# A change to a kernel

A Trainium2 kernel in Tile for eight cores. Each change is traced through the code before it is run; then its result is given, and at the end why.

## The inputs

From the reference program:

~~~python
kernel_name = 'mk_flamingo_gated_d1_seqx_r4_cf25af'
~~~

The reference program's inputs, by name, type and shape, before any split over the cores:

~~~text
x: bfloat16 [16, 512, 256]
ctx_512: bfloat16 [16, 1601, 128]
g_xattn: bfloat16 [1]
g_ffn: bfloat16 [1]
L0_xattn_Wk: bfloat16 [256, 256]
L0_xattn_bk: bfloat16 [256]
L0_xattn_Wq: bfloat16 [256, 256]
L0_xattn_bq: bfloat16 [256]
L0_xattn_Wv: bfloat16 [256, 256]
L0_xattn_bv: bfloat16 [256]
L0_xattn_Wck: bfloat16 [128, 256]
L0_xattn_bck: bfloat16 [256]
L0_xattn_Wcq: bfloat16 [256, 256]
L0_xattn_bcq: bfloat16 [256]
L0_xattn_Wcv: bfloat16 [128, 256]
L0_xattn_bcv: bfloat16 [256]
L0_xattn_Wp: bfloat16 [256, 256]
L0_xattn_bp: bfloat16 [256]
L0_ffn_Wg: bfloat16 [256, 32]
L0_ffn_W1: bfloat16 [32, 256, 128]
L0_ffn_W2: bfloat16 [32, 128, 256]
L0_ffn_W3: bfloat16 [32, 256, 128]
L0_ffn_Ws1: bfloat16 [256, 256]
L0_ffn_Ws2: bfloat16 [256, 256]
L0_ffn_Ws3: bfloat16 [256, 256]
~~~

## The kernel

This version passes the check below. Parts that the changes do not touch are left out, as marked.

~~~python
import concourse.bass as bass
import concourse.tile as tile
from concourse import mybir
from concourse.masks import make_identity
from concourse.kernels.custom_comms.mesh import tile_mesh_allgather_device
F32 = mybir.dt.float32
BF = mybir.dt.bfloat16
I32 = mybir.dt.int32
AF = mybir.ActivationFunctionType
OP = mybir.AluOpType
AX = mybir.AxisListType
PSUM = bass.MemoryType.PSUM
DRAM = bass.MemoryType.DRAM
ET = mybir.EngineType
T, D, NKC, CC, H, E, HID = 512, 256, 1601, 128, 16, 32, 128
NKT = 13
REM = NKC - 12 * 128
TINY = 2.0**-43
BLOCKS = [(0, 0, 256), (0, 256, 256), (1, 0, 256), (1, 256, 128), (1, 384, 128)]
GROUPS = [list(range(8))]
def input_shard_spec():
    return {}
class Unit:
    lag = [1.0]
    def __init__(self, gen, now):
        self.gen, self.done = gen, False
        self.now = now
        self.step(now)
    def step(self, now):
        try:
            r = next(self.gen)
            self.cost, self.ready, self.hold = r[0], now + r[1] * self.lag[0], len(r) > 2
        except StopIteration:
            self.done = True
class Metered:
    def __init__(self, eng):
        self.eng, self.ns = eng, 0.0
    def __getattr__(self, name):
        f = getattr(self.eng, name)
        def call(*args, **kw):
            n = 1
            for d in kw.get("out", args[0] if args else None).shape[1:]:
                n *= d
            self.ns += 130 + 0.85 * n
            return f(*args, **kw)
        return call
def careful(tc, ins, out):
    nc = tc.nc
    V, S, G, PE = nc.vector, nc.scalar, nc.gpsimd, nc.tensor
    CAP = 4 * 16 * T * 4 // E
    with (
        tc.tile_pool(name="f_c", bufs=1) as cp,
        tc.tile_pool(name="f_b", bufs=1) as bp,
        tc.tile_pool(name="f_w", bufs=2) as wk,
        tc.tile_pool(name="f_pS", bufs=1, space=PSUM) as pS,
        tc.tile_pool(name="f_pM", bufs=2, space=PSUM) as pM,
        tc.tile_pool(name="f_pA", bufs=1, space=PSUM) as pA,
    ):
        def ps(dt=F32):
            return pM.tile([128, 512] if dt == F32 else [128, 1024], dt, name="fm", tag="fm")[:]
        w = {}
        for nm in ("Wk", "Wq", "Wcq", "Wv", "Wck", "Wcv"):
            a = ins["L0_xattn_" + nm]
            w[nm] = cp.tile([128, a.shape[0] // 128, D], BF, name="f" + nm)
            nc.sync.dma_start(out=w[nm][:], in_=a.rearrange("(p c) f -> p c f", p=128))
        wp = cp.tile([128, 2, D], BF, name="fWp")
        nc.sync.dma_start(out=wp[:], in_=ins["L0_xattn_Wp"].rearrange("(c p) f -> p c f", p=128))
        wg = cp.tile([128, 2, E], BF, name="fWg")
        nc.sync.dma_start(out=wg[:], in_=ins["L0_ffn_Wg"].rearrange("(p c) e -> p c e", p=128))
        w1 = cp.tile([128, E + 2, 2, HID], BF, name="fw1")
        w3 = cp.tile([128, E + 2, 2, HID], BF, name="fw3")
        w2 = cp.tile([128, E + 2, D], BF, name="fw2")
# ... lines 73 to 80 left out
        rows = cp.tile([128, 7, D], BF, name="frows")
        for i, nm in enumerate(("bq", "bk", "bcq", "bck", "bv", "bcv", "bp")):
            nc.sync.dma_start(out=rows[:, i, :], in_=ins["L0_xattn_" + nm].rearrange("(o f) -> o f", o=1).broadcast_to([128, D]))
        gx = cp.tile([128, 2], BF, name="fgx")
        nc.sync.dma_start(out=gx[:, 0:1], in_=ins["g_xattn"].rearrange("(o f) -> o f", o=1).broadcast_to([128, 1]))
        nc.sync.dma_start(out=gx[:, 1:2], in_=ins["g_ffn"].rearrange("(o f) -> o f", o=1).broadcast_to([128, 1]))
        tg = cp.tile([128, 2], F32, name="ftg")
        S.activation(tg[:], gx[:], AF.Tanh)
        ident = cp.tile([128, 128], BF, name="fid")
        make_identity(nc, ident[:])
        ones = cp.tile([128, 128], BF, name="fones")
        V.memset(ones[:], 1.0)
        before = cp.tile([128, 128], BF, name="fbefore")
        V.memset(before[:], 1.0)
        G.affine_select(out=before[:], in_=before[:], pattern=[[1, 128]], compare_op=OP.is_gt, fill=0.0, base=0, channel_multiplier=-1)
        neg = cp.tile([128, 4, T], F32, name="fneg")
# ... lines 97 to 99 left out
        hr = cp.tile([128, 4, 2, 16], BF, name="fhr")
        V.memset(hr[:], 0.0)
        V.memset(hr[:, :, 0, :], 1.0)
        half = cp.tile([128, 2], F32, name="fhalf")
# ... lines 104 to 107 left out
        bias = cp.tile([128, 2, 4], F32, name="fbias")
# ... lines 109 to 113 left out
        bvs = cp.tile([128, D], F32, name="fbvs")
        V.tensor_tensor(bvs[:], rows[:, 4, :], rows[:, 5, :], op=OP.add)
        bpg = cp.tile([128, D], F32, name="fbpg")
        V.tensor_scalar(bpg[:], rows[:, 6, :], tg[:, 0:1], None, op0=OP.mult)
        eps = cp.tile([128, 1], F32, name="feps")
        V.memset(eps[:], 1e-5)
        run = cp.tile([128, E], F32, name="frun")
        V.memset(run[:], 0.0)
        def norm(dst, src):
            st = wk.tile([128, 6], F32, name="fst")
            mv = wk.tile([128, 2], F32, name="fmv")
            sd = wk.tile([128, 1], F32, name="fsd")
            V.bn_stats(st[:], src)
            V.bn_aggr(mv[:], st[:])
            S.activation(sd[:], mv[:, 1:2], AF.Sqrt, bias=eps[:])
            V.reciprocal(sd[:], sd[:])
            V.tensor_scalar(dst, src, mv[:, 0:1], sd[:], op0=OP.subtract, op1=OP.mult)
        with tc.For_i(0, 16, name="f_batch") as b:
            x = bp.tile([128, 4, D], BF, name="fx")
            nc.sync.dma_start(out=x[:], in_=ins["x"][bass.ds(b, 1)].rearrange("o (t p) d -> p (o t) d", p=128))
            cx = bp.tile([128, NKT, CC], BF, name="fcx")
# ... lines 135 to 138 left out
            xT = bp.tile([128, 2, T], BF, name="fxT")
            for t in range(4):
                xn = wk.tile([128, D], BF, name="fxn")
# ... lines 142 to 146 left out
            cT = bp.tile([128, NKT * 128], BF, name="fcT")
# ... lines 148 to 151 left out
            kT = bp.tile([128, 2, T], BF, name="fkT")
            qT = bp.tile([128, 2, 4, T], BF, name="fqT")
            kcT = bp.tile([128, 2, NKT * 128], BF, name="fkcT")
            vS = bp.tile([128, 4, D], BF, name="fvS")
            vC = bp.tile([128, NKT, D], BF, name="fvC")
            for g in range(2):
                gs = slice(g * 128, g * 128 + 128)
                for nm, bi in (("Wk", 1), ("Wq", 0), ("Wcq", 2)):
# ... lines 160 to 162 left out
                    if nm == "Wk":
                        V.tensor_scalar(kT[:, g, :], mt, bias[:, g, 1:2], None, op0=OP.add)
                    else:
                        for s in range(2):
                            V.tensor_scalar(qT[:, bi // 2, 2 * g + s, :], mt, bias[:, g, bi : bi + 1], half[:, s : s + 1], op0=OP.add, op1=OP.mult)
                for k0 in range(0, NKT, 4):
                    n = min(4, NKT - k0) * 128
                    mt = ps()
                    PE.matmul(mt[:, 0:n], w["Wck"][:, 0, gs], cT[:, k0 * 128 : k0 * 128 + n], start=True, stop=True)
                    V.tensor_scalar(kcT[:, g, k0 * 128 : k0 * 128 + n], mt[:, 0:n], bias[:, g, 3:4], None, op0=OP.add)
            for t in range(4):
                mt = ps()
# ... lines 175 to 181 left out
            with tc.For_i(0, 4, name="f_tile") as t:
                yb = wk.tile([128, D], F32, name="fyb")
                qt = wk.tile([128, 2, 4, 128], BF, name="fqt")
                for sc in range(2):
                    V.tensor_copy(qt[:, sc], qT[:, sc, :, bass.ds(t * 128, 128)])
                for hd in range(H):
# ... lines 188 to 190 left out
                    for sc, kk, vv, nk in ((0, kT, vS, T), (1, kcT, vC, NKC)):
                        sp = pS.tile([128, 2048], F32, name="fS")
# ... lines 193 to 196 left out
                        if sc == 0:
                            sm = wk.tile([128, T], F32, name="fsm")
                            V.tensor_tensor(sm[:], src, neg[:, bass.ds(t, 1), :].rearrange("p o k -> p (o k)"), op=OP.add)
                            src = sm[:]
                        mx = wk.tile([128, 2], F32, name="fmx")
                        V.tensor_reduce(mx[:, 0:1], src, axis=AX.X, op=OP.max)
                        V.tensor_scalar(mx[:, 0:1], mx[:, 0:1], -0.25, None, op0=OP.mult)
                        P = wk.tile([128, NKT * 128], BF, name="fP")
                        if sc:
# ... lines 206 to 209 left out
                        PT = wk.tile([128, NKT, 128], BF, name="fPT")
# ... lines 211 to 216 left out
                        y = pA.tile([128, 16], F32, name="fy")
# ... lines 218 to 220 left out
                yh = wk.tile([128, D], BF, name="fyh")
# ... lines 222 to 225 left out
                yT = wk.tile([128, 2, 128], BF, name="fyT")
# ... lines 227 to 230 left out
                x2 = wk.tile([128, D], F32, name="fx2")
                V.scalar_tensor_tensor(x2[:], mt[:, 0:D], tg[:, 0:1], bpg[:], op0=OP.mult, op1=OP.add)
                V.tensor_tensor(x2[:], x2[:], x[:, bass.ds(t, 1), :].rearrange("p o d -> p (o d)"), op=OP.add)
                xn = wk.tile([128, D], BF, name="fxn2")
# ... lines 235 to 238 left out
                xT2 = wk.tile([128, 2, 128], BF, name="fxT2")
# ... lines 240 to 243 left out
                lg = wk.tile([128, E], F32, name="flg")
                V.tensor_copy(lg[:], mt[:, 0:E])
                mx = wk.tile([128, 8], F32, name="fmx8")
                V.max(mx[:], lg[:])
                ng = wk.tile([128, 2], F32, name="fng")
                V.tensor_scalar(ng[:, 0:1], mx[:, 0:1], -1.0, None, op0=OP.mult)
                ex = wk.tile([128, E], F32, name="fex")
                S.activation(ex[:], lg[:], AF.Exp, bias=ng[:, 0:1], accum_out=ng[:, 1:2])
                V.reciprocal(ng[:, 1:2], ng[:, 1:2])
                V.tensor_copy(mx[:, 4:8], mx[:, 0:1].broadcast_to([128, 4]))
                rp = wk.tile([128, E], F32, name="frp")
                V.match_replace(rp[:], mx[:], lg[:], 3.0e38)
                mk = wk.tile([128, E], BF, name="fmk")
# ... lines 257 to 260 left out
                rr = wk.tile([128, E], F32, name="frr")
# ... lines 262 to 264 left out
                wv = wk.tile([128, E], F32, name="fwv")
                V.scalar_tensor_tensor(wv[:], ex[:], ng[:, 1:2], rr[:], op0=OP.mult, op1=OP.mult)
                ya = wk.tile([128, D], F32, name="fya")
                V.memset(ya[:], 0.0)
                for e in range(E + 2):
                    mt = ps()
# ... lines 271 to 273 left out
                    th = wk.tile([128, 128], F32, name="fth")
                    S.activation(th[:], mt[:, 0:128], AF.Tanh, scale=0.5)
                    u = wk.tile([128, 128], F32, name="fu")
                    V.scalar_tensor_tensor(u[:], th[:], 1.0, mt[:, 0:128], op0=OP.add, op1=OP.mult)
                    v = wk.tile([128, 128], BF, name="fv")
                    V.scalar_tensor_tensor(v[:], u[:], 0.5, mt[:, 128:256], op0=OP.mult, op1=OP.mult)
                    mo = ps()
                    PE.matmul(mo[:, 0:D], v[:], w2[:, e, :], start=True, stop=True)
                    V.scalar_tensor_tensor(ya[:], mo[:, 0:D], wv[:, e : e + 1] if e < E else 1.0, ya[:], op0=OP.mult, op1=OP.add)
                o = wk.tile([128, D], BF, name="fo")
                V.scalar_tensor_tensor(o[:], ya[:], tg[:, 1:2], x2[:], op0=OP.mult, op1=OP.add)
                nc.sync.dma_start(out=out[bass.ds(b, 1)].rearrange("o q d -> (o q) d")[bass.ds(t * 128, 128), :], in_=o[:])
def kernel(tc, ins, outs):
    with tc.tile_pool(name="flag", bufs=1) as fp:
        fine = fp.tile([1, 1], I32, name="fine")
        fast(tc, ins, outs, fine)
        ok = tc.nc.values_load(fine[0:1, 0:1], min_val=0, max_val=1)
        with tc.If(ok < 1):
            careful(tc, ins, outs[0])
def fast(tc, ins, outs, fine):
    nc = tc.nc
    V, S, G, PE = Metered(nc.vector), nc.scalar, nc.gpsimd, nc.tensor
# ... lines 296 to 298 left out
    with (
        tc.tile_pool(name="const", bufs=1) as cp,
        tc.tile_pool(name="work", bufs=2) as wk,
        tc.tile_pool(name="probs", bufs=6) as pp,
        tc.tile_pool(name="dram", bufs=5, space=DRAM) as dp,
        tc.tile_pool(name="psS", bufs=3, space=PSUM) as psS,
        tc.tile_pool(name="psA", bufs=1, space=PSUM) as psA,
        tc.tile_pool(name="psM", bufs=1, space=PSUM) as psM,
        tc.manual_schedule(engines={ET.PE, ET.Activation, ET.DVE}),
    ):
        wide = [True, 0]
        def misc(dt=F32):
            if wide[0]:
                wide[1] += 1
                if wide[1] % 3 or wide[0] == 2:
                    t = psS.tile([128, 1024] if dt == F32 else [128, 2048], dt, name="S", tag="S")
                    return t[:, 0 : 512 if dt == F32 else 1024]
            return psM.tile([128, 512] if dt == F32 else [128, 1024], dt, name="m", tag="m")[:]
        xt, cx = [], []
        for b in range(2):
            t = cp.tile([128, 4, D], BF, name=f"x{b}")
            xt.append(t)
            c = cp.tile([128, NKT, CC], BF, name=f"ctx{b}")
            V.memset(c[:, 12, :], 0.0)
            cx.append(c)
        def load_batch(b):
            src = ins["x"][bass.ds(pid * 2 + b, 1)].rearrange("o (t p) d -> p (o t) d", p=128)
            nc.sync.dma_start(out=xt[b][:, 0:2], in_=src[:, 0:2])
            nc.sync.dma_start(out=xt[b][:, 2:4], in_=src[:, 2:4])
            cs = ins["ctx_512"][bass.ds(pid * 2 + b, 1)]
            for k0, k1 in ((0, 4), (4, 12)):
                nc.sync.dma_start(out=cx[b][:, k0:k1, :], in_=cs[:, k0 * 128 : k1 * 128, :].rearrange("o (t p) d -> p (o t) d", p=128))
            nc.sync.dma_start(out=cx[b][0:REM, 12, :], in_=cs[:, 1536:NKC, :].rearrange("o p d -> p (o d)"))
        wraw = {}
        def load_w(nm, q):
            w = ins["L0_xattn_" + nm]
            t = cp.tile([128, w.shape[0] // 128, D], BF, name=nm + "r")
            q.dma_start(out=t[:], in_=w.rearrange("(p c) f -> p c f", p=128))
            wraw[nm] = t
        warm = cp.tile([128, 1], F32, name="warm")
        V.memset(warm[:], 0.0)
        S.activation(warm[:], warm[:], AF.Exp)
        brow = cp.tile([4, D], BF, name="brow")
        brow2 = cp.tile([2, D], BF, name="brow2")
        def load_b(i, nm, q):
            q.dma_start(out=(brow[i : i + 1, :] if i < 4 else brow2[i - 4 : i - 3, :]), in_=ins["L0_xattn_" + nm].rearrange("(o f) -> o f", o=1))
# ... lines 345 to 357 left out
        wp = cp.tile([128, 2, D], BF, name="wp")
        nc.sync.dma_start(out=wp[:], in_=ins["L0_xattn_Wp"].rearrange("(c p) f -> p c f", p=128))
        bpb = cp.tile([128, D], BF, name="bpb")
        nc.sync.dma_start(out=bpb[:], in_=ins["L0_xattn_bp"].rearrange("(o f) -> o f", o=1).broadcast_to([128, D]))
        gx = cp.tile([128, 2], BF, name="gx")
        nc.sync.dma_start(out=gx[:, 0:1], in_=ins["g_xattn"].rearrange("(o f) -> o f", o=1).broadcast_to([128, 1]))
        nc.sync.dma_start(out=gx[:, 1:2], in_=ins["g_ffn"].rearrange("(o f) -> o f", o=1).broadcast_to([128, 1]))
        wg = cp.tile([128, 2, E], BF, name="wg")
        nc.sync.dma_start(out=wg[:], in_=ins["L0_ffn_Wg"].rearrange("(p c) e -> p c e", p=128))
        load_batch(1)
        wall = cp.tile([128, E + 2, 3 * D], BF, name="wall")
# ... lines 369 to 379 left out
        ident = cp.tile([128, 128], BF, name="ident")
        make_identity(nc, ident[:])
        tri = cp.tile([128, 2, 128], BF, name="tri")
        G.memset(tri[:], 1.0)
        G.affine_select(out=tri[:], in_=tri[:], pattern=[[0, 2], [1, 128]], compare_op=OP.is_ge, fill=0.0, base=0, channel_multiplier=-1)
        tg = cp.tile([128, 2], F32, name="tg")
        bpg = cp.tile([128, D], F32, name="bpg")
        half = cp.tile([128, 2], F32, name="half")
        hr = cp.tile([128, 4, 2, 16], BF, name="hr")
# ... lines 389 to 394 left out
        halfb = cp.tile([128, 2], BF, name="halfb")
        V.tensor_copy(halfb[:], half[:])
        bias = cp.tile([128, 2, 6], F32, name="bias")
        bvs = cp.tile([128, 2], F32, name="bvs")
        mhalf = cp.tile([128, 4], F32, name="mhalf")
        G.memset(mhalf[:], -0.5)
        def make_bias():
            for g in range(2):
                mt = misc(BF)
                PE.transpose(mt[:, 0:4], brow[:, g * 128 : (g + 1) * 128], ident[0:4, 0:4])
                V.tensor_copy(bias[:, g, 0:4], mt[:, 0:4])
        def make_bvs():
            mt = misc(BF)
            for g in range(2):
                PE.transpose(mt[:, 2 * g : 2 * g + 2], brow2[:, g * 128 : (g + 1) * 128], ident[0:2, 0:2])
            V.tensor_copy(bias[:, :, 4:6], mt[:, 0:4].rearrange("p (g i) -> p g i", g=2))
            V.tensor_tensor(bvs[:], bias[:, :, 4], bias[:, :, 5], op=OP.add)
            V.tensor_scalar(bvs[:], bvs[:], 1.0 / TINY, None, op0=OP.mult)
        def ln_stats(src, mv, t):
            st = wk.tile([128, 6], F32, name="st", bufs=4)
            V.bn_stats(st[:], src)
            V.bn_aggr(mv[:, t, :], st[:])
        def rsqrt(mv, n, gap, newton=False):
            y = wk.tile([128, 4], F32, name="rsy")
            v = wk.tile([128, 4], F32, name="rsv")
            V.tensor_scalar(v[:, 0:n], mv[:, 0:n, 1], 1e-5, None, op0=OP.add)
            if newton:
                a = wk.tile([128, 4], F32, name="rsa")
# ... lines 423 to 433 left out
        def ln_apply(dst, src, mv, y, t):
            V.tensor_scalar(dst, src, mv[:, t, 0:1], y[:, t : t + 1], op0=OP.subtract, op1=OP.mult)
        kT, kcT, vS, vC, qT, qcT, vSf, vCf = {}, {}, {}, {}, {}, {}, {}, {}
        done = set()
        def project(b):
            mv = cp.tile([128, 4, 2], F32, name=f"mv{b}")
            xn = wk.tile([128, 4, D], BF, name="xna", bufs=1)
            xT = wk.tile([128, 2, T], BF, name="xT", bufs=1)
            kT[b] = cp.tile([128, 2, T], BF, name=f"kT{b}")
            qT[b] = cp.tile([128, 4, T], BF, name=f"qT{b}")
            qcT[b] = cp.tile([128, 4, T], BF, name=f"qcT{b}")
            kcT[b] = cp.tile([128, 2, NKT * 128], BF, name=f"kcT{b}")
            vSf[b] = cp.tile([128, 4 * H * 17 + 16], BF, name=f"vS{b}")
            vCf[b] = cp.tile([128, NKT * H * 17 + 16], BF, name=f"vC{b}")
# ... lines 448 to 455 left out
            def evac(X, dst, src, bi):
                if X is S:
                    S.activation(dst, src, AF.Identity, bias=bi)
                else:
                    X.tensor_scalar(dst, src, bi, None, op0=OP.add)
            def proj(nm, g, lo, hi):
                mt = misc()
                for c in range(2):
                    if c:
                        yield hi - lo, 0, 1
                    PE.matmul(mt[:, 0 : hi - lo], wraw[nm][:, c, g * 128 : (g + 1) * 128], xT[:, c, lo:hi], start=(c == 0), stop=(c == 1))
                return mt[:, 0 : hi - lo]
            def qp(dst, nm, bi, g, lo=0, hi=T):
                mt = yield from proj(nm, g, lo, hi)
                if b == 0:
                    for s_ in range(2):
                        V.tensor_scalar(dst[:, 2 * g + s_, lo:hi], mt, bias[:, g, bi : bi + 1], half[:, s_ : s_ + 1], op0=OP.add, op1=OP.mult)
                else:
                    q_ = wk.tile([128, T], BF, name="qraw", bufs=2)
                    V.tensor_scalar(q_[:, lo:hi], mt, bias[:, g, bi : bi + 1], None, op0=OP.add)
                    for s_ in range(2):
                        G.tensor_tensor(dst[:, 2 * g + s_, lo:hi], q_[:, lo:hi], halfb[:, s_ : s_ + 1].broadcast_to([128, hi - lo]), op=OP.mult)
                for t in range(lo, hi, 256):
                    done.add((nm, b, g, t // 256))
            def kp(g, lo=0, hi=T, X=V):
                mt = yield from proj("Wk", g, lo, hi)
                evac(X, kT[b][:, g, lo:hi], mt, bias[:, g, 1:2])
                for t in range(lo, hi, 256):
                    done.add(("Wk", b, g, t // 256))
            def vproj(t2):
                mt = misc()
                for t in range(2):
                    if t:
                        yield 512, 0, 1
                    for c in range(2):
                        PE.matmul(mt[:, t * 256 : t * 256 + 256], xT[:, c, (t2 * 2 + t) * 128 : (t2 * 2 + t + 1) * 128], wraw["Wv"][:, c, :], start=(c == 0), stop=(c == 1))
                V.tensor_copy(vS[b][:, t2 * 2 : t2 * 2 + 2, :, 0:16].rearrange("p t h d -> p (t h) d"), mt.rearrange("p (th d) -> p th d", d=16))
                done.add(("Wv", b, t2 * 2))
                done.add(("Wv", b, t2 * 2 + 1))
            ctxT = wk.tile([128, NKT * 128], BF, name="ctxT", bufs=1)
            def cT(k0, X=V):
                n = min(4, NKT - k0)
                mt = misc(BF)
                for k in range(n):
                    PE.transpose(mt[:, k * 128 : (k + 1) * 128], cx[b][:, k0 + k, :], ident[:])
                if X is S:
                    S.copy(ctxT[:, k0 * 128 : (k0 + n) * 128], mt[:, 0 : n * 128])
                else:
                    V.tensor_copy(ctxT[:, k0 * 128 : (k0 + n) * 128], mt[:, 0 : n * 128])
            def kc(g, k0):
                n = min(4, NKT - k0)
                mt = misc()
                PE.matmul(mt[:, 0 : n * 128], wraw["Wck"][:, 0, g * 128 : (g + 1) * 128], ctxT[:, k0 * 128 : (k0 + n) * 128], start=True, stop=True)
                evac(S if b == 0 and g == 0 and k0 <= 4 else V, kcT[b][:, g, k0 * 128 : (k0 + n) * 128], mt[:, 0 : n * 128], bias[:, g, 3:4])
                for k in range(k0, k0 + n):
                    done.add(("Wck", b, g, k))
            def vc(k0):
                n = min(2, NKT - k0)
                mt = misc()
                for k in range(n):
                    PE.matmul(mt[:, k * 256 : k * 256 + 256], ctxT[:, (k0 + k) * 128 : (k0 + k + 1) * 128], wraw["Wcv"][:, 0, :], start=True, stop=True)
                V.tensor_copy(vC[b][:, k0 : k0 + n, :, 0:16].rearrange("p t h d -> p (t h) d"), mt[:, 0 : n * 256].rearrange("p (th d) -> p th d", d=16))
                for k in range(k0, k0 + n):
                    done.add(("Wcv", b, k))
            def ctxpart():
                for k0 in range(0, NKT, 4):
                    yield 512, 0, 1
                    cT(k0)
                    yield 512, 700
                    kc(0, k0)
                    for k in range(k0, min(NKT, k0 + 4), 2):
                        yield 512, 700
                        vc(k)
            def norm(h, gap):
                tt = (2 * h, 2 * h + 1)
                for t in tt:
                    ln_stats(xt[b][:, t, :], mv, t)
                yield 0, 700
                mvh = mv[:, 2 * h : 2 * h + 2]
                y_ = yield from rsqrt(mvh, 2, gap)
                if b == 0 and h == 0:
                    cT(0, S)
                    cT(4, S)
                for t in tt:
                    ln_apply(xn[:, t, :], xt[b][:, t, :], mvh, y_, t - 2 * h)
            def xnT(h):
                mt = misc(BF)
                mv_ = mt[:, 0:512].rearrange("p (c t) -> p c t", c=2)
                for t in (2 * h, 2 * h + 1):
                    for c in range(2):
                        PE.transpose(mv_[:, c, (t - 2 * h) * 128 : (t - 2 * h + 1) * 128], xn[:, t, :].rearrange("p (d c) -> p c d", c=2)[:, c, :], ident[:])
                V.tensor_copy(xT[:, :, 256 * h : 256 * h + 256], mv_)
            def keys(g):
                for k0 in range(0, NKT, 4):
                    if g == 0 and not (b == 0 and k0 < 8):
                        yield 512, 0, 1
                        cT(k0)
                    yield 512, 700
                    kc(g, k0)
                    if g == 0:
                        for k in range(k0, min(NKT, k0 + 4), 2):
                            yield 512, 700
                            vc(k)
# ... lines 559 to 610 left out
        def add_unit(gen, prio=2):
            u = Unit(gen, now[0])
            u.prio = prio
            units.append(u)
            units.sort(key=lambda v: v.prio)
            return u
# ... lines 617 to 640 left out
        def need(key):
            u = proj_units[key[1]]
            while key not in done:
                for o in units:
                    while o.hold and not o.done and o is not u:
                        o.step(now[0])
                u.step(now[0])
                now[0] += 600
        steps, cur, w = [], [], 0
        for bi, (b, q0, Q) in enumerate(BLOCKS):
            for g in range(4):
                segs = [(0, kt, max(0, kt * 128 - q0)) for kt in range((q0 + Q) // 128)] + [(1, kt, 0) for kt in range(NKT)]
                for si, (sc, kt, lo) in enumerate(segs):
                    last = si == len(segs) - 1
                    while lo < Q:
                        n = min(Q - lo, 512 - w)
# ... lines 657 to 665 left out
        yqs = {}
        x2s = {}
        def normalise(bi, g, acc):
            b, q0, Q = BLOCKS[bi]
            n = Q // 128
            if g == 0:
                yqs[bi] = wk.tile([128, n, D], BF, name=f"yq{n}")
            rc = wk.tile([128, 2, 2, 4], F32, name="rc")
            V.reciprocal(rc[:, 0:n], acc[:, 0:n, :, :, 16])
            ty = wk.tile([128, 2, 2, 4, 16], F32, name="ty", bufs=1)
# ... lines 676 to 681 left out
        def emit_S(st):
            sp = [psS.tile([128, 1024], F32, name="S", tag="S")[:].rearrange("p (h q) -> p h q", h=2) for _ in range(2)]
# ... lines 684 to 694 left out
        def emit_exp(st, sp):
            W = st[-1][6] + st[-1][5]
            Ps = []
            for hp in range(2):
                P = pp.tile([128, 2, 512], BF, name="P")
                Ps.append(P)
                S.activation(P[:, :, 0:W], sp[hp][:, :, 0:W], AF.Exp, scale=0.25)
            for s in st:
                if s[7]:
                    for P in Ps:
                        (V if scattering else G).tensor_tensor(P[:, :, s[6] : s[6] + 128], P[:, :, s[6] : s[6] + 128], tri[:], op=OP.mult)
            return Ps
# ... lines 707 to 710 left out
        def emit_AV():
            while avq:
# ... lines 713 to 715 left out
                if first:
                    accs[0] = psA.tile([128, 2, 2, 4, 32], F32, name="acc")
# ... lines 718 to 724 left out
        mvall = cp.tile([128, 8, 2], F32, name="mvall")
        macc = cp.tile([128, E], F32, name="macc")
        G.memset(macc[:], 0.0)
        def post(bi):
# ... lines 729 to 731 left out
            xb = wk.tile([128, n, D], F32, name=f"xb{n}", bufs=1)
# ... lines 733 to 735 left out
            yT = wk.tile([128, 2, Q], BF, name=f"yT{n}", bufs=1)
# ... lines 737 to 740 left out
            for c in range(2):
                V.tensor_scalar(yT[:, c, :], mt[:, c * Q : (c + 1) * Q], bvs[:, c : c + 1], None, op0=OP.add)
            if bi == 0:
                V.tensor_scalar(wp[:], wp[:], TINY, None, op0=OP.mult)
            yield 512, 700
            x2 = cp.tile([128, n, D], F32, name=f"x2_{bi}")
            mt = misc()
            for t in range(n):
                if t:
                    yield 512, 0, 1
                for c in range(2):
                    PE.matmul(mt[:, t * D : (t + 1) * D], yT[:, c, t * 128 : (t + 1) * 128], wp[:, c, :], start=(c == 0), stop=(c == 1))
            V.scalar_tensor_tensor(x2[:], mt[:, 0 : n * D].rearrange("p (t d) -> p t d", d=D), tg[:, 0:1], xb[:], op0=OP.mult, op1=OP.add)
            yield 0, 1000
            mv = mvall[:, 2 * bi - (bi == 4) : 2 * bi - (bi == 4) + n]
            xn = wk.tile([128, n, D], BF, name=f"xnf{n}")
# ... lines 757 to 763 left out
            xT2 = cp.tile([128, 2, Q], BF, name=f"xT2_{bi}", tag="xT2" if n == 2 else f"xT2_{bi}")[:]
# ... lines 765 to 774 left out
            lg = wk.tile([128, n, E], F32, name=f"lg{n}")
            V.tensor_copy(lg[:], mt[:, 0 : n * E].rearrange("p (t e) -> p t e", e=E))
            mx = wk.tile([128, n, 8], F32, name=f"mx{n}")
            ng = wk.tile([128, n], F32, name=f"ng{n}")
            for t in range(n):
                V.max(mx[:, t, :], lg[:, t, :])
            late = wide[0] == 2
            V.tensor_scalar(ng[:], mx[:, :, 0], -0.5 if late else -1.0, None, op0=OP.mult)
            yield 0, 2000
            ex = wk.tile([128, n, E], F32, name=f"ex{n}")
            sm = wk.tile([128, n], F32, name=f"sm{n}")
            for t in range(n):
                if late:
                    S.activation(ex[:, t, :], lg[:, t, :], AF.Tanh, scale=0.5, bias=ng[:, t : t + 1])
                    dn = wk.tile([128, E], F32, name="rp")
# ... lines 790 to 794 left out
            wv = wk.tile([128, n, E], BF, name=f"wv{n}")
            rs = wk.tile([128, n], F32, name=f"rs{n}")
            V.reciprocal(rs[:], sm[:])
            yield 0, 600
            mk = wk.tile([128, n, E], BF, name=f"mk{n}")
            for t in range(n):
                yield 0, 300
                V.tensor_copy(mx[:, t, 4:8], mx[:, t, 0:1].broadcast_to([128, 4]))
                rp = wk.tile([128, E], F32, name="rp")
# ... lines 804 to 807 left out
            if n == 1:
                yield 128, 700 if bi < 4 else 2500
                wT = wk.tile([E, Q], BF, name="wT", bufs=1)
# ... lines 811 to 813 left out
                wd = dp.tile([E, Q], BF, name=f"wd{bi}", bufs=1)
# ... lines 815 to 817 left out
                if bi == 4:
                    yield 0, 2500
                x2s[bi] = (x2, xT2, wd)
                return
            x2s[bi] = (x2, xn, mk, wv)
            if bi == 1:
                add_unit(moe((0, 1)))
# ... lines 825 to 827 left out
            for s_ in range(2):
# ... lines 829 to 835 left out
                hs = wk.tile([128, 2, 2, 128], BF, name="hs", bufs=3)
                V.tensor_copy(hs[:].rearrange("p a b c -> p (a b c)"), hp)
                yield 0, 3000
                th = wk.tile([128, 256], BF, name="th", bufs=3)
# ... lines 840 to 842 left out
                u = wk.tile([128, 256], BF, name="u")
                V.scalar_tensor_tensor(u[:], th[:], 1.0, h1, op0=OP.add, op1=OP.mult)
                g_ = wk.tile([128, 256], BF, name="vsh")
# ... lines 846 to 849 left out
            for t in range(n):
                if t:
                    yield 512, 0, 1
                for s_ in range(2):
                    PE.matmul(ym[:, t * D : (t + 1) * D], gs[s_][:, t * 128 : (t + 1) * 128], w2[:, E + s_, :], start=(s_ == 0), stop=(s_ == 1))
            V.scalar_tensor_tensor(x2[:], ym.rearrange("p (t d) -> p t d", d=D), tg[:, 1:2], x2[:], op0=OP.mult, op1=OP.add)
        ones = cp.tile([128, 128], BF, name="ones")
        G.memset(ones[:], 1.0)
        before = cp.tile([128, 128], BF, name="before")
        G.memset(before[:], 1.0)
        G.affine_select(out=before[:], in_=before[:], pattern=[[1, 128]], compare_op=OP.is_gt, fill=0.0, base=0, channel_multiplier=-1)
        e64 = cp.tile([128, E], F32, name="e64")
        G.iota(e64[:], pattern=[[64, E]], base=1, channel_multiplier=0, allow_small_or_imprecise_dtypes=True)
        pio = cp.tile([128, 1], F32, name="pio")
        G.iota(pio[:], pattern=[[0, 1]], base=0, channel_multiplier=1, allow_small_or_imprecise_dtypes=True)
        zrow = cp.tile([128, D], BF, name="zrow")
        ones_e = cp.tile([128, E], F32, name="ones_e")
        G.memset(ones_e[:], 1.0)
        moe_dram = {}
        for si, rows in ((0, 4096), (2, 3072)):
            xs = dp.tile([rows, D], BF, name=f"xs{si}", bufs=1)
            ys = dp.tile([rows, D], BF, name=f"ys{si}", bufs=1)
            moe_dram[si] = (xs, ys, rows)
        gp = [cp.tile([128, 2, 2, 128], BF, name=f"gp{i}") for i in range(3)]
# ... lines 874 to 876 left out
        def moe(bis):
            xs, ys, rows = moe_dram[bis[0]]
            tiles = [(bi, t) for bi in bis for t in range(2)]
            nT = len(tiles)
            nch = rows // 128
            nov = (nch - 16) * 2
            yield 32 * 14, 2500
            rk = misc()
            for i, (bi, t) in enumerate(tiles):
                for k in range(i):
                    PE.matmul(rk[:, i * E : (i + 1) * E], ones[:], x2s[tiles[k][0]][2][:, tiles[k][1], :], start=(k == 0), stop=False)
                PE.matmul(rk[:, i * E : (i + 1) * E], before[:], x2s[bi][2][:, t, :], start=(i == 0), stop=True)
            for k in range(nT):
                PE.matmul(rk[:, nT * E : (nT + 1) * E], ones[:], x2s[tiles[k][0]][2][:, tiles[k][1], :], start=(k == 0), stop=(k == nT - 1))
            R = wk.tile([128, 4, E], F32, name="R", bufs=1)
            R = R[:, 0:nT]
            V.tensor_copy(R, rk[:, 0 : nT * E].rearrange("p (t e) -> p t e", e=E))
            yield 0, 500, 1
            ni = wk.tile([128, E], I32, name="ni", bufs=1)
            V.tensor_scalar(ni[:], rk[:, nT * E : (nT + 1) * E], 64.0, -1.0, op0=OP.max, op1=OP.add)
            V.tensor_scalar(ni[:], ni[:], 6, None, op0=OP.logical_shift_right)
            yield 0, 500
            nf = wk.tile([128, E], F32, name="nf", bufs=1)
            V.tensor_copy(nf[:], ni[:])
            inc = wk.tile([128, E], F32, name="inc", bufs=1)
            V.tensor_tensor_scan(inc[:], ones_e[:], nf[:], 0.0, OP.mult, OP.add)
            yield 0, 500
            df = wk.tile([128, E], F32, name="df", bufs=1)
# ... lines 905 to 908 left out
            sl = wk.tile([128, 4, E], F32, name="sl", bufs=1)
# ... lines 910 to 914 left out
            yield 0, 500
            for i, (bi, t) in enumerate(tiles):
                V.tensor_tensor(sl[:, i], sl[:, i], x2s[bi][2][:, t, :], op=OP.mult)
            yield 0, 500
            top = wk.tile([128, 4, 8], F32, name="top", bufs=1)
            for i in range(nT):
                V.max(top[:, i, :], sl[:, i])
            idx = wk.tile([128, 4, 4], I32, name="idx", bufs=2)
            V.tensor_scalar(idx[:, 0:nT], top[:, 0:nT, 0:4], -1.0, None, op0=OP.add)
            yield 0, 400
            oe = wk.tile([128, 1], F32, name="oe", bufs=2)
            oj = wk.tile([128, E], F32, name="oj", bufs=1)
            V.scalar_tensor_tensor(oj[:], inc[:], pio[:, 0:1], ones_e[:], op0=OP.is_le, op1=OP.mult, accum_out=oe[:])
            oei = wk.tile([128, 1], I32, name="oei", bufs=2)
            V.tensor_scalar(oei[:], oe[:], 31.0, None, op0=OP.min)
            sc = []
            scattering.append(1)
            for i, (bi, t) in enumerate(tiles):
                for k in range(4):
                    d = nc.gpsimd.indirect_dma_start(out=xs[:], out_offset=bass.IndirectOffsetOnAxis(ap=idx[:, i, k : k + 1], axis=0), in_=x2s[bi][1][:, t, :], in_offset=None)
                    if k % 2:
                        yield 0, 400
                    for o in sc:
                        tc.declare_no_dep(d.ins, o.ins, reason="distinct slots")
                    sc.append(d)
            yield 0, 700
            w4 = wk.tile([128, 4, 4], F32, name="w4", bufs=2)
            w4j = wk.tile([128, E], F32, name="w4j", bufs=1)
            for i, (bi, t) in enumerate(tiles):
                for k in range(4):
                    if k % 2 == 0:
                        yield 0, 400
                    V.scalar_tensor_tensor(w4j[:], sl[:, i], top[:, i, k : k + 1], x2s[bi][3][:, t, :], op0=OP.is_equal, op1=OP.mult, accum_out=w4[:, i, k : k + 1])
            while not mbuf.get("read", True):
                yield 0, 300
            mbuf["read"] = False
            if "xg" not in mbuf:
                two = [cp.tile([128, 10, D], BF, name=f"xw{i}", tag=tag) for i, tag in enumerate(("kcT0", "vC0"))]
                mbuf["xg"] = [t[:, 0:4, :] for t in two] + [cp.tile([128, 4, D], BF, name="xg2", tag="x0")[:]]
                mbuf["ow"] = [cp.tile([128, 2, 3, D], BF, name=f"ow{i}", tag=tag)[:] for i, tag in enumerate(("qT0", "qcT0"))]
                mbuf["ow"] += [t[:, 4:10, :].rearrange("p (i w) d -> p i w d", i=2) for t in two]
                mbuf["ow"] += [cp.tile([128, 2, 3, D], BF, name="ow4")[:], cp.tile([128, 2, 3, D], BF, name="ow5", tag="ctx1")[:]]
                mbuf["xT"] = [cp.tile([128, 2, 512], BF, name=f"xsT{i}", tag=tag) for i, tag in enumerate(("kT0", "vS0"))]
                mbuf["yg"] = [cp.tile([128, 4, D], BF, name="yg0", tag="ctx0"), wk.tile([128, 4, D], BF, name="yg1", tag="ctxT", bufs=1)]
                yb2 = wk.tile([128, 2, 2, D], BF, name="yb", tag="xna", bufs=1)
                mbuf["yb"] = [yb2[:, 0], yb2[:, 1]] + [cp.tile([128, 2, D], BF, name=f"yb{i}")[:] for i in range(2)]
                mbuf["n"] = 0
            xg, ow, xsT, yg, yb = (mbuf[k] for k in ("xg", "ow", "xT", "yg", "yb"))
            def reload(q):
                n4 = min(4, nch - q * 4)
                nc.sync.dma_start(out=xg[q % 3][:, 0:n4], in_=xs[q * 512 : q * 512 + n4 * 128].rearrange("(k p) d -> p k d", p=128))
            def overflow_weights(j):
                for i in range(2):
                    e = nc.sync.value_load(oei[2 * j + i : 2 * j + i + 1, 0:1], min_val=0, max_val=E - 1)
                    o = ow[j % len(ow)][:, i]
                    nc.sync.dma_start(out=o.rearrange("p w d -> p (w d)"), in_=wall[:, bass.ds(e, 1), :].rearrange("p o f -> p (o f)"))
            for q in range(3):
# ... lines 972 to 974 left out
            mbuf["busy"] = True
            for j in range(len(ow)):
                overflow_weights(j)
            yield 512, 14000 if nT == 4 else 2500
            scattering.clear()
            def wt(c, i):
                if c < 16:
                    e = 2 * c + i
                    return w1[:, e], w3[:, e], w2[:, e, :]
                o = ow[(c - 16) % len(ow)][:, i]
                return o[:, 0].rearrange("p (c h) -> p c h", c=2), o[:, 1].rearrange("p (c h) -> p c h", c=2), o[:, 2, :]
            ev = {}
# ... lines 987 to 989 left out
            def after(key, ns):
                while key not in ev or now[0] < ev[key] + ns * Unit.lag[0]:
                    yield 0, 100
# ... lines 993 to 1010 left out
            def stage_h():
                for p in range(npair):
# ... lines 1013 to 1029 left out
                    hs = wk.tile([128, 2, 2, 128], BF, name="hs", bufs=3)
# ... lines 1031 to 1038 left out
            def stage_g():
                for p in range(npair):
# ... lines 1041 to 1048 left out
                    else:
                        th = wk.tile([128, 2, 128], BF, name="th", bufs=3)
                        S.activation(th[:, 0:np_], hs[:, 0, 0:np_], AF.Tanh, scale=0.5)
                        yield 0, 1800
                        u = wk.tile([128, 2, 128], BF, name="u")
# ... lines 1054 to 1061 left out
            def stage_y():
                for p in range(npair):
# ... lines 1064 to 1068 left out
                    for k in range(np_):
                        if k:
                            yield 512, 0, 1
                        for i in range(2):
                            PE.matmul(ym[:, k * D : (k + 1) * D], gt[:, k, i, :], wt(2 * p + k, i)[2], start=(i == 0), stop=(i == 1))
                    yo = yb[p % len(yb)][:, 0:np_, :]
                    (S.copy if wide[0] == 2 else V.tensor_copy)(yo, ym[:, 0 : np_ * D].rearrange("p (k d) -> p k d", d=D))
                    nc.sync.dma_start(out=ys[2 * p * 128 : (2 * p + np_) * 128].rearrange("(k p) d -> p k d", p=128), in_=yo)
                    ev["y", p] = now[0]
                    for k in range(np_):
                        j = 2 * p + k - 16
                        if 0 <= j < nch - 16 - len(ow):
                            overflow_weights(j + len(ow))
            for st in (stage_y, stage_g, stage_h, stage_t):
                add_unit(st())
            yield from after(("y", npair - 1), 0)
            mbuf["busy"] = False
            while wide[0] != 2:
                yield 0, 500
            for i, (bi, t) in enumerate(tiles):
                o = yg[i % 2]
                for k in range(4):
                    nc.gpsimd.indirect_dma_start(out=o[:, k, :], out_offset=None, in_=ys[:], in_offset=bass.IndirectOffsetOnAxis(ap=idx[:, i, k : k + 1], axis=0))
                yield 0, 6000 if i == 0 else 2000
                ya = wk.tile([128, D], F32, name="ya", bufs=1)
                V.tensor_scalar(ya[:], o[:, 0, :], w4[:, i, 0:1], None, op0=OP.mult)
                for k in range(1, 4):
                    V.scalar_tensor_tensor(ya[:], o[:, k, :], w4[:, i, k : k + 1], ya[:], op0=OP.mult, op1=OP.add)
                yield 0, 700
                if i % 2 == 0:
                    snd = wk.tile([128, 2, D], BF, name="snd", bufs=2)
                result(snd, i % 2, (bi, t), ya[:])
                if i % 2:
                    send(snd, tiles[i - 1 : i + 1])
        def ffn(bi):
            _, xT2, wd = x2s[bi]
            yield 1536, 0
            wbs = {}
            for e0 in range(0, E, 16):
                if bi == 3:
                    wbs[e0] = cp.tile([128, 16, 128], BF, name=f"wb{e0}", tag=("qT1", "qcT1")[e0 // 16])
                else:
                    wbs[e0] = wk.tile([128, 16, 128], BF, name="wb", bufs=2)
                (S if bi == 4 else nc.sync).dma_start(out=wbs[e0][:], in_=wd[e0 : e0 + 16].rearrange("(o e) q -> o (e q)", o=1).broadcast_to([128, 16 * 128]))
            if bi == 3:
                y = psA.tile([128, D], F32, name="y", tag="acc")
            else:
                y = psM.tile([128, D], F32, name="y2", tag="m")
            pend = []
            cnt = [0]
            def second():
                e, ne, g_ = pend.pop(0)
                for i in range(ne):
                    cnt[0] += 1
                    PE.matmul(y[:], g_[:, i, :], w2[:, e + i, :], start=(cnt[0] == 1), stop=(cnt[0] == E + 2))
            for e, ne in [(E, 2)] + [(e, 4) for e in range(0, E, 4)]:
                yield 512 * ne, 0
                h = psS.tile([128, 1024], F32, name="S", tag="S")[:].rearrange("p (w i q) -> p w i q", w=2, i=4)
                for i in range(ne):
                    for k, w in enumerate((w1, w3)):
                        for c in range(2):
                            PE.matmul(h[:, k, i, :], w[:, e + i, c, :], xT2[:, c, :], start=(c == 0), stop=(c == 1))
                th = pp.tile([128, 4, 128], BF, name="P", tag="P")
                S.activation(th[:, 0:ne], h[:, 0, 0:ne], AF.Silu)
                h3 = pp.tile([128, 4, 128], BF, name="P", tag="P")
                S.activation(h3[:, 0:ne], h[:, 1, 0:ne], AF.Copy)
                gm = wk.tile([128, 4, 128], BF, name="gmx", bufs=4)
                if e < E:
                    v = wk.tile([128, 4, 128], BF, name="v")
                    V.tensor_tensor(v[:], th[:], h3[:], op=OP.mult)
                    V.tensor_tensor(gm[:], v[:], wbs[e // 16 * 16][:, e % 16 : e % 16 + 4, :], op=OP.mult)
                else:
                    V.tensor_tensor(gm[:, 0:ne], th[:, 0:ne], h3[:, 0:ne], op=OP.mult)
                pend.append((e, ne, gm))
                if len(pend) > 3:
                    yield 1024, 0
                    second()
            while pend:
                yield 1024, 0
                second()
            yield 0, 0
            snd = wk.tile([128, 2, D], BF, name="snd", bufs=2)
            result(snd, 0, (bi, 0), y[:])
            send(snd, [(bi, 0)], bi == 4)
        nsent = [0]
        outq = []
        def result(snd, i, tok, y):
            V.scalar_tensor_tensor(snd[:, i, :], y, tg[:, 1:2], x2s[tok[0]][0][:, tok[1], :], op0=OP.mult, op1=OP.add)
        def send(snd, toks, last=False):
            n = len(toks)
            rcv = cp.tile([128, 8 * 512], BF, name=f"rcv{nsent[0]}", tag=("kcT1", "vC1")[nsent[0] % 2])[:, 0 : 8 * n * D].rearrange("p (r f) -> p r f", r=8)
            nsent[0] += 1
            tile_mesh_allgather_device(tc, rcv, snd[:, 0:n].rearrange("p t d -> p (t d)"), "R p f -> S p R f", replica_groups=GROUPS)
            if last:
                flush_out(True)
            for i, (bi, t) in enumerate(toks):
                b, q0, Q = BLOCKS[bi]
                o = out.rearrange("(r b) q d -> b q r d", b=2)[b, q0 + t * 128 : q0 + (t + 1) * 128]
                if last:
                    nc.sync.dma_start(out=o, in_=rcv)
                else:
                    outq.append((now[0] + 6000, o, rcv[:, :, i * D : (i + 1) * D]))
        def flush_out(all_=False):
            while outq and (all_ or now[0] >= outq[0][0]):
                _, o, r = outq.pop(0)
                nc.sync.dma_start(out=o, in_=r)
        def verdict():
            ck = cp.tile([128, E + 1], BF, name="ck")
            fc = cp.tile([128, 8], F32, name="fc")
            V.tensor_copy(ck[:, 0:E], macc[:])
            V.tensor_scalar(fc[:], mvall[:, :, 1], 0.0, None, op0=OP.mult)
            fs = cp.tile([128, 1], F32, name="fs")
            V.tensor_reduce(fs[:], fc[:], axis=AX.X, op=OP.add)
            V.tensor_copy(ck[:, E : E + 1], fs[:])
            al = cp.tile([128, 8, E + 1], BF, name="al")
            tile_mesh_allgather_device(tc, al[:], ck[:], "R p f -> S p R f", replica_groups=GROUPS)
            yield
            sm = cp.tile([128, E + 1], BF, name="cks")
# ... lines 1187 to 1190 left out
            top = cp.tile([1, 2], F32, name="ckt")
            V.tensor_reduce(top[:, 0:1], mt[0:1, 0:E], axis=AX.X, op=OP.max)
            V.tensor_tensor(top[:, 1:2], top[:, 0:1], mt[0:1, E : E + 1], op=OP.add)
            V.tensor_scalar(fine[:], top[:, 1:2], 4.0 * 16 * T * 4 / E, None, op0=OP.is_le)
        proj_units[0] = Unit(project(0), 0.0)
        need(("Wq", 0, 0, 0))
        sp = emit_S(steps[0])
        Ps = emit_exp(steps[0], sp)
        S.activation(tg[:], gx[:], AF.Tanh)
        G.tensor_scalar(bpg[:], bpb[:], tg[:, 0:1], None, op0=OP.mult)
        proj_units[0].prio = 1
        units.append(proj_units[0])
        for i in range(len(steps)):
            prev = (steps[i], Ps)
            if i + 1 < len(steps):
                if any(BLOCKS[s[0]][0] == 1 for s in steps[i + 1]) and 1 not in proj_units:
                    proj_units[1] = add_unit(project(1), 1)
# ... lines 1208 to 1223 left out
            run_units(452)
            if i + 1 < len(steps):
                Ps = emit_exp(steps[i + 1], sp)
        while avq:
# ... lines 1228 to 1232 left out
        while True:
            if not started and 3 in x2s:
                started.append(add_unit(ffn(3), 3))
            if len(started) == 1 and 4 in x2s and started[0].done:
                started.append(add_unit(ffn(4), 3))
                vd = verdict()
                next(vd)
            if not units and len(started) == 2:
                break
            run_units(300)
# ... lines 1243 to 1247 left out
~~~

## The check

Each version is built for the chip and then run in the instruction-level simulator with its race detector on. The run must end, and the outputs must be finite and agree with the reference within bounds. A version can fail by a data race, a semaphore race, a deadlock, NaN or inf, wrong values, a read of memory that it has not written, or a refusal by the build. The simulator fills memory that was never written with NaN and refuses most reads of bytes that still belong to an earlier tile. Tile gives a tile its slot at its first write; tiles of one tag take their slots in the order in which the code first writes them, while other ready work may be reordered; a deadlock over slots is found when the kernel is built.

## Change 1, to the kernel above

~~~diff
--- before.py
+++ after.py
@@ -945,6 +945,7 @@
                     if k % 2 == 0:
                         yield 0, 400
                     V.scalar_tensor_tensor(w4j[:], sl[:, i], top[:, i, k : k + 1], x2s[bi][3][:, t, :], op0=OP.is_equal, op1=OP.mult, accum_out=w4[:, i, k : k + 1])
+            V.tensor_scalar(w4[:, 0 : len(tiles)], w4[:, 0 : len(tiles)], tg[:, 1:2], None, op0=OP.mult)
             while not mbuf.get("read", True):
                 yield 0, 300
             mbuf["read"] = False
@@ -1090,14 +1091,11 @@
                 for k in range(4):
                     nc.gpsimd.indirect_dma_start(out=o[:, k, :], out_offset=None, in_=ys[:], in_offset=bass.IndirectOffsetOnAxis(ap=idx[:, i, k : k + 1], axis=0))
                 yield 0, 6000 if i == 0 else 2000
-                ya = wk.tile([128, D], F32, name="ya", bufs=1)
-                V.tensor_scalar(ya[:], o[:, 0, :], w4[:, i, 0:1], None, op0=OP.mult)
-                for k in range(1, 4):
-                    V.scalar_tensor_tensor(ya[:], o[:, k, :], w4[:, i, k : k + 1], ya[:], op0=OP.mult, op1=OP.add)
-                yield 0, 700
                 if i % 2 == 0:
                     snd = wk.tile([128, 2, D], BF, name="snd", bufs=2)
-                result(snd, i % 2, (bi, t), ya[:])
+                ya = wk.tile([128, D], F32, name="ya", bufs=1)
+                for k in range(4):
+                    V.scalar_tensor_tensor(snd[:, i % 2, :] if k == 3 else ya[:], o[:, k, :], w4[:, i, k : k + 1], ya[:] if k else x2s[bi][0][:, t, :], op0=OP.mult, op1=OP.add)
                 if i % 2:
                     send(snd, tiles[i - 1 : i + 1])
         def ffn(bi):
~~~

### Trace

1. Hunk 1 adds one VectorE `tensor_scalar` in `moe`, which scales `w4[:, 0 : len(tiles)]` in place by `tg[:, 1:2]`. It comes after the accumulator loop and before the wait on `mbuf`. Hunk 2 drops the `tensor_scalar` seed, the `yield 0, 700` and the call to `result`. It moves the `snd` tile call ahead of the `ya` tile call, and runs four `scalar_tensor_tensor` ops starting from `x2s[bi][0][:, t, :]` and ending in `snd[:, i % 2, :]`. Tags touched are `w4` (bufs=2), `ya` (bufs=1) and `snd` (bufs=2). No PSUM bank or hand-written semaphore is touched.

2. Is every scaled byte of `w4` written first? For `bis=(0, 1)`, `tiles` has 4 entries: i=0,k=0 writes `w4[:,0,0]`, i=2,k=1 writes `w4[:,2,1]`, and i=3,k=3 writes `w4[:,3,3]`, which is 16 columns. The added op covers `[128, 4, 4]`. For the block of `si` 2 (256 queries, 2 tiles), 8 columns are written and 8 are scaled. The slice stops at `len(tiles)`, so the unwritten half is not read.

3. The last accumulator write, `accum_out=w4[:, i, k : k + 1]`, stands directly before the scaling on the same engine. The Trainium skill's VectorE page warns that the DRAIN does not make a same-engine read-after-write safe and that a semaphore is needed. Both accesses name the tile `w4`, so Tile records the dependence and emits that wait; `manual_schedule` fixes the order, and nothing printed turns dependence tracking off for this tile. `declare_no_dep` names only the scatter DMAs.

4. Are the operands legal? `w4` is F32 in SBUF and `tg` is F32 `[128, 2]`, so `tg[:, 1:2]` is a `[128, 1]` pointer scalar. Input and output cover identical bytes, not a partial overlap. The `Metered` wrapper takes `args[0].shape`, which is `[128, nT, 4]` here, so its cost loop runs.

5. Who writes `tg`? `S.activation(tg[:], gx[:], AF.Tanh)` is issued after the first `emit_exp`, ahead of the main loop over `steps`. `moe` is created only inside `post(1)` or later, and the removed `result` read the same column. Lines 389 to 394 are left out; no printed line alters that column later.

6. Values by hand: before, `ya = sum(o_k*w4_k)` and then `snd = ya*tg1 + x2`. After, k=0 gives `o_0*w4_0*tg1 + x2` into `ya`; k=1 and k=2 add to `ya`; k=3 adds the last term and writes `snd`. The conditional `ya[:] if k else x2s...` picks x2 only at k=0, and `snd` is picked only at k==3. The sum is equal up to fp32 rounding, with one rounding to BF at the end. The gate is not applied twice, because `result` is no longer called here; it remains for `ffn`.

7. Is x2 complete when read? `post` ends with `V.scalar_tensor_tensor(x2[:], ym..., tg[:, 1:2], x2[:])`, the shared experts, after `add_unit(moe(...))`. Within each tile's iteration the read of x2 moves earlier by one 700 yield. Before it come the yields of `moe` (2500, the 500s, then 14000 or 2500), the wait on `("y", npair - 1)`, the loop `while wide[0] != 2`, and `6000 if i == 0`. `post` after the launch shows yields of a few thousand. `run_units` is left out, so the printed lines support the order without proving it, and within each iteration the old read stood only 700 later.

8. Can the slots lock? For i=0, `snd` is called first, but `ya` is first written at k=0 and `snd` at k=3; the tags differ, so order within each holds. For i=1 the same `snd` takes half 1, then `send` runs. Between the first write of `snd` and its second half stood 2000 plus 700; now only 2000 stands, so a half-filled `snd` is held for less time against `ffn` and the other `moe`. `ya` for i+1 waits on the k=3 read of `ya` for i, which is already issued.

9. Gathers: each `o[:, k, :]` is written by an indirect DMA ahead of the reading op, and Tile waits on its completion. For i=2, `yg[0]` is rewritten after the k=3 read for i=0, a tracked write-after-read. Inputs `o` BF and `ya` or `x2` F32 are both SBUF and start at partition 0, so the quadrant hazard of the VectorE page does not arise. Half 1 of `snd` is written before `send` reads both halves.

10. No fault was found. The riskiest new access is the immediate read of `w4` after its accumulator write, closed by the shared name `w4` under Tile's tracking; next is the earlier x2 read, guarded by `while wide[0] != 2` and the 6000 yield. The forecast is that the version passes.

Verdict before the run: it passes the check (chance of passing: 91 in 100).

### Result

The version passed the check.

## Why change 1 passed

A near version read memory that it had not written, or went out of bounds:

~~~text
concourse.bass_interp.WorkerFailure: Worker process crashed during simulation: 1 (exit code 1), 2 (exit code 1), 3 (exit code 1), 4 (exit code 1), 5 (exit code 1), 6 (exit code 1), 7 (exit code 1), 8 (exit code 1)
Worker 1 raised RuntimeError: Attempt to read data for sbuf tensor w4_5183 (id: 470) accessed memory that's partially uninitialized
(The other workers' errors are in this exception's `raised`, and on stderr.)
~~~

From that version to this one:

~~~diff
--- before.py
+++ after.py
@@ -946,5 +946,5 @@
                         yield 0, 400
                     V.scalar_tensor_tensor(w4j[:], sl[:, i], top[:, i, k : k + 1], x2s[bi][3][:, t, :], op0=OP.is_equal, op1=OP.mult, accum_out=w4[:, i, k : k + 1])
-            V.tensor_scalar(w4[:], w4[:], tg[:, 1:2], None, op0=OP.mult)
+            V.tensor_scalar(w4[:, 0 : len(tiles)], w4[:, 0 : len(tiles)], tg[:, 1:2], None, op0=OP.mult)
             while not mbuf.get("read", True):
                 yield 0, 300
~~~

The place where change 1 could most easily have broken is the extent of the scaling. `w4` is always taken as `[128, 4, 4]`, but the accumulator loop writes `w4[:, i, k : k + 1]` only for `i` in `tiles`.

With `bis = (0, 1)` there are four tiles and all 16 columns are written. `moe` also allows two tiles (`14000 if nT == 4 else 2500`, and `moe_dram` has an entry 2). Blocks 3 and 4 go to `ffn`, so the second launch is presumably block 2 alone. That call is in left-out lines. There, 8 of 16 columns are written.

The near version read all of `w4[:]`, and the simulator stopped at `w4_5183` as "partially uninitialized". The message does not name the instruction. The whole-tile `tensor_scalar` is the only differing line. With four tiles its two forms cover the same bytes, so the fault lies in a launch with fewer; as `moe` takes two tiles per block, that is a two-tile launch. `w4[:, 0 : len(tiles)]` bounds both read and write to what was written.

The deciding rule is the check's own: a VectorE op such as this `tensor_scalar` may not read memory never written. The later reads `w4[:, i, k : k + 1]` stay inside the slice. The algebra also holds: the sum of `o*w4*tg` plus x2 equals the former `ya*tg + x2`, up to rounding.

The trace in hindsight. Step 2 decided it: it counted 16 of 16 columns for four tiles and 8 of 16 for two, and closed the read with the `len(tiles)` slice. That is the very risk on which the near version failed. Step 10 then named the accumulator-to-scaling order as riskiest, although the run singles out the slice extent.

The two-tile launch in step 2 rests on left-out lines, which step 2 does not say; steps 5 and 7 do name theirs. The pass settles, for the simulator, the doubts over `tg`, the earlier x2 read and the `snd` slots. It says nothing about the chip.

To carry over. When a per-tile operation on a fixed-size buffer is replaced by one operation over the buffer, compare its extent with what the writing loop fills on the smallest trip count, not only the largest.
